# A change to a kernel

A Trainium2 kernel in raw Bass. Each change is traced through the code before it is run; then its result is given, and at the end why.

## The inputs

The reference program's inputs, by name, type and shape:

~~~text
dense_ctx: float32 [1024, 16]
ids: int32 [1024, 39]
tbl_0: float32 [12500, 16]
tbl_1: float32 [12500, 16]
tbl_2: float32 [125000, 16]
tbl_3: float32 [12500, 16]
tbl_4: float32 [1000, 16]
tbl_5: float32 [1250, 16]
tbl_6: float32 [1250, 16]
tbl_7: float32 [12500, 16]
tbl_8: float32 [1250, 16]
tbl_9: float32 [12500, 16]
tbl_10: float32 [125000, 16]
tbl_11: float32 [125000, 16]
tbl_12: float32 [12500, 16]
tbl_13: float32 [1000, 16]
tbl_14: float32 [125000, 16]
tbl_15: float32 [125000, 16]
tbl_16: float32 [125000, 16]
tbl_17: float32 [1000, 16]
tbl_18: float32 [125000, 16]
tbl_19: float32 [1250, 16]
tbl_20: float32 [1250, 16]
tbl_21: float32 [12500, 16]
tbl_22: float32 [1000, 16]
tbl_23: float32 [1000, 16]
tbl_24: float32 [1000, 16]
tbl_25: float32 [1000, 16]
tbl_26: float32 [12500, 16]
tbl_27: float32 [125000, 16]
tbl_28: float32 [1250, 16]
tbl_29: float32 [125000, 16]
tbl_30: float32 [1000, 16]
tbl_31: float32 [1250, 16]
tbl_32: float32 [1000, 16]
tbl_33: float32 [12500, 16]
tbl_34: float32 [12500, 16]
tbl_35: float32 [12500, 16]
tbl_36: float32 [1250, 16]
tbl_37: float32 [1250, 16]
tbl_38: float32 [125000, 16]
W_top1: float32 [400, 512]
b_top1: float32 [512]
W_top2: float32 [512, 256]
b_top2: float32 [256]
W_top3: float32 [256, 1]
L0_rec_f0: float32 [1521, 128]
L0_rec_f1: float32 [4992, 128]
L0_rec_f2: float32 [4992, 128]
~~~

## The kernel

This version passes the check below. Parts that the changes do not touch are left out, as marked.

~~~python
import concourse.bass as bass
from concourse import mybir
from contextlib import ExitStack
FP32 = mybir.dt.float32
F32R = mybir.dt.float32r
I32 = mybir.dt.int32
ALU = mybir.AluOpType
ACT = mybir.ActivationFunctionType
AX = mybir.AxisListType
B, F, D, H = 1024, 39, 16, 128
N1, N2, ND = 512, 256, 16
P = 128
BLK_B = P // D
TILE_B = 4 * BLK_B
QUADS = B // P
TILES, BLOCKS = 4, 16
COLS = 4 * P
REP = 3
FX = F + 1
SPARE = P - REP * F
PAIRK = 7
FULL = PAIRK - 1
WHOLE_SHIFTS = REP * FULL
END_FIELDS, END_SHIFTS = 10, 4
END = END_FIELDS * END_SHIFTS
LAST_ROWS = REP * END
X_AT = 320
X_LOADS, END_LOADS, PARTNER_LOADS, WIDE_STORES, DIAG_LOADS = REP + 1, REP, REP + 1 + REP, 2, BLK_B
PIECES = 10
A_PIECES = [0, 2, 4, 6, 8]
D_PIECES = [1, 3, 5, 7, 9]
D_OPS = sum(min(4, F - 4 * q) for q in D_PIECES)
PARTS = 4 * len(A_PIECES)
WARM_UP = 14
TREE = 3
BANKS = 4
S_PAIR = [3 + 4 * k for k in range(PAIRK)]
S_HIGH = [x + 1 for x in S_PAIR]
S_LOW = [x + 2 for x in S_PAIR]
S_SUM = [x + 7 for x in S_PAIR]
S_XBANK = 1
S_XEND = S_PAIR[FULL - 1] + 2
S_X = 17
G_LAG = 3
G_STEP = {10 * n + 32: (0, n) for n in range(4, BLOCKS - G_LAG)}
G_STEP.update({49: (0, 0), 53: (0, 1), 60: (0, 2), 64: (0, 3), 2: (1, 13), 12: (1, 14), 22: (1, 15)})
L3_STEP = 4
S_L3 = range(39, 39 + (F + L3_STEP - 1) // L3_STEP)
S_L3_COPY = 49
S_H1 = range(79, 79 + N1 // P)
S_RELU1 = range(83, 85)
S_H2 = range(119, 119 + N2 // P)
S_RELU2 = 122
S_Y = 159
Q_HALVE, Q_FINISH = 7, 8
LAST_HALVE, LAST_FINISH = [1, 7], [2, 8]
CURS = 3
FIELDS = 4
GATHERS = (F + FIELDS - 1) // FIELDS
WIDE = F + 20
def rows_of(k):
    return P if k < FULL else LAST_ROWS
def g_made(u, at):
    late = [s for s, (back, _) in G_STEP.items() if s < at and (back == 0 or u > 0)]
    return max(0, u * BLOCKS - G_LAG) + len(late)
def x_turned(u, at):
    return min(QUADS * TILES, u * TILES + 1 + len([i for i in range(TILES) if 4 * PIECES * i + S_X <= at]))
def cin_kernel(nc, t, out):
    ctx = ExitStack()
    with ctx:
        def sb(name, shape, dt=FP32):
            return ctx.enter_context(nc.sbuf_tensor(name, shape, dt))
        def bank(name):
            return ctx.enter_context(nc.psum_tensor(name, [P, 512], FP32))
        def sem(name):
            return ctx.enter_context(nc.semaphore(name))
# ... lines 77 to 95 left out
        x_end = [sb(f"x_end{i}", [LAST_ROWS, COLS]) for i in range(2)]
        partners = [sb(f"partners{i}", [P, PAIRK, COLS]) for i in range(2)]
# ... lines 98 to 104 left out
        x_diag = [sb(f"x_diag{i}", [P, 4, BLK_B, FX]) for i in range(2)]
        G = sb("G", [P, TILES, FX, TILE_B])
# ... lines 107 to 112 left out
        x_bank = bank("x_bank")
# ... lines 114 to 129 left out
        x_wide = t["x_wide"]
# ... lines 131 to 141 left out
        gathered = [sem(f"gathered{i}") for i in range(2)]
        rows_ready = sem("rows_ready")
        ones_set = sem("ones_set")
        x_rep_loaded = [sem(f"x_rep_loaded{i}") for i in range(2)]
        x_end_loaded = [sem(f"x_end_loaded{i}") for i in range(2)]
        transposed = sem("transposed")
        x_cols_ready = sem("x_cols_ready")
        x_bank_ready = sem("x_bank_ready")
        first_partners = sem("first_partners")
        rows_stored = sem("rows_stored")
        wide_stored = sem("wide_stored")
        partners_loaded = [sem(f"partners_loaded{i}") for i in range(2)]
        pairs_ready = sem("pairs_ready")
        pairs_hi_ready = sem("pairs_hi_ready")
        pairs_lo_ready = sem("pairs_lo_ready")
        pairs_used = sem("pairs_used")
        cur1_hi_ready = sem("cur1_hi_ready")
        cur1_lo_ready = sem("cur1_lo_ready")
        sum1_ready = sem("sum1_ready")
        l2d_ready = sem("l2d_ready")
        l2a_ready = sem("l2a_ready")
        acc_done = sem("acc_done")
        prod_done = sem("prod_done")
        tree_done = sem("tree_done")
        halved = sem("halved")
        cur2_ready = sem("cur2_ready")
        diag_cleared = sem("diag_cleared")
        x_diag_loaded = [sem(f"x_diag_loaded{i}") for i in range(2)]
        g_ready = sem("g_ready")
# ... lines 171 to 189 left out
        def wait(eng, s, value):
            if not isinstance(value, int) or value > 0:
                eng.wait_ge(s, value)
        def value(eng, v):
            if not isinstance(v, int):
                eng.compute_val(v)
            return v
        def over_quads(eng, quad):
            for u in range(QUADS):
                quad(u, u == 0, u == QUADS - 1)
        @block.sync
        def _(sp):
# ... lines 202 to 206 left out
            sp.dma_start(w0_swapped, t["w0_swapped"].rearrange("(k p) m -> p k m", p=P)).then_inc(w0_loaded, 16)
            for (part, cols), loaded in zip(w1_raw, w1_loaded):
                sp.dma_start(part, t["w1"][cols, :].rearrange("(f g) m -> g f m", g=H)).then_inc(loaded, 16)
            sp.dma_start(shift_rows, t["shift_rows"]).then_inc(const_loaded, 16)
            def store_tile(tile, i):
                gathers = value(sp, (tile - i % 2) * GATHERS * 8 + GATHERS * 16)
                flat = x_wide[bass.ds(tile, 1), :, :]
                src = emb[i % 2]
                sp.wait_ge(gathered[i % 2], gathers)
                whole = bass.AP(flat.tensor, flat.offset, [[D, P], [FIELDS * COLS, GATHERS], [1, D]])
                sp.dma_start(whole, src[:]).then_inc(rows_stored, 16)
                some = bass.AP(flat.tensor, flat.offset + (F + 1) * COLS, [[D, (FIELDS - 1) * TILE_B], [1, D]])
                sp.dma_start(some, src[TILE_B:P, 0, :]).then_inc(wide_stored, 16)
                more = bass.AP(flat.tensor, flat.offset + (F + FIELDS) * COLS, [[D, P], [FIELDS * COLS, 4], [1, D]])
                sp.dma_start(more, src[:, 1:5, :]).then_inc(wide_stored, 16)
            def load_x(tile, i):
                wait(sp, pairs_ready, (tile - 1) * PAIRK)
                wait(sp, x_cols_ready, tile - 1)
                sp.wait_ge(rows_stored, (tile + 1) * 16)
                first = x_wide[bass.ds(tile, 1), 0:F, :].rearrange("o r c -> (o r) c")
                for r in range(REP):
                    sp.dma_start(x_rep[i % 2][r * F:(r + 1) * F, :], first).then_inc(x_rep_loaded[i % 2], 16)
                sp.dma_start(x_rep[i % 2][REP * F:P, :], first[0:SPARE, :]).then_inc(x_rep_loaded[i % 2], 16)
                end = first[SPARE:SPARE + 1, :]
                src = bass.AP(end.tensor, end.offset, [[0, END_SHIFTS], [COLS, END_FIELDS], [1, COLS]])
                for r in range(REP):
                    sp.dma_start(x_end[i % 2][r * END:(r + 1) * END, :], src).then_inc(x_end_loaded[i % 2], 16)
                sp.wait_ge(wide_stored, (tile + 1) * WIDE_STORES * 16)
            def load_partners(tile, i):
                if tile == 2:
                    sp.wait_ge(pairs_lo_ready, PAIRK)
                flat = x_wide[bass.ds(tile, 1), :, :]
                for r in range(REP):
                    src = bass.AP(flat.tensor, flat.offset + r * COLS, [[COLS, F], [REP * COLS, FULL], [1, COLS]])
                    sp.dma_start(partners[i % 2][r * F:(r + 1) * F, 0:FULL, :], src
                                 ).then_inc(partners_loaded[i % 2], 16)
                src = bass.AP(flat.tensor, flat.offset + WHOLE_SHIFTS * COLS,
                              [[COLS, SPARE], [COLS, FULL], [1, COLS]])
                sp.dma_start(partners[i % 2][REP * F:P, 0:FULL, :], src).then_inc(partners_loaded[i % 2], 16)
                src = bass.AP(flat.tensor, flat.offset + (SPARE + WHOLE_SHIFTS) * COLS,
                              [[COLS, END_SHIFTS], [COLS, END_FIELDS], [1, COLS]])
                for r in range(REP):
                    sp.dma_start(partners[i % 2][r * END:(r + 1) * END, FULL, :], src
                                 ).then_inc(partners_loaded[i % 2], 16)
            def load_diag(tile, i):
                turned, used = value(sp, tile + 1), value(sp, (tile - 1) * 4)
                sp.wait_ge(x_cols_ready, turned)
                wait(sp, g_ready, used)
                for b in range(BLK_B):
                    at = slice(b * D, (b + 1) * D)
                    sp.dma_start(x_diag[i % 2][at, :, b, :], x_cols[i][at]).then_inc(x_diag_loaded[i % 2], 16)
            store_tile(0, 0)
            load_x(0, 0)
            store_tile(1, 1)
            load_x(1, 1)
            sp.wait_ge(w0_lo_ready, 1)
            load_partners(1, 1)
            sp.wait_ge(diag_cleared, 2)
            load_diag(0, 0)
            def quad(u, first, last):
                for i in range(TILES):
                    tile, ahead = u * TILES + i, not (last and i >= TILES - 2)
                    if ahead:
                        store_tile(tile + 2, (i + 2) % TILES)
                        load_x(tile + 2, (i + 2) % TILES)
                        load_partners(tile + 2, (i + 2) % TILES)
                    if not (last and i == TILES - 1):
                        load_diag(tile + 1, (i + 1) % TILES)
                    if first and i == 0:
                        load_top()
            def load_top():
                sp.dma_start(w2[:], t["w2"].rearrange("(f g) m -> g f m", g=H)).then_inc(top_loaded, 16)
                sp.dma_start(wt1[:], t["wt1"].rearrange("(k p) n -> p k n", p=P)).then_inc(top_loaded, 16)
                sp.dma_start(wt2[:], t["wt2"].rearrange("(k p) n -> p k n", p=P)).then_inc(top_loaded, 16)
                sp.dma_start(wt3[:], t["wt3"]).then_inc(top_loaded, 16)
                sp.dma_start(bt1[:], t["bt1"]).then_inc(top_loaded, 16)
                sp.dma_start(bt2[:], t["bt2"]).then_inc(top_loaded, 16)
                sp.dma_start(dense[:], t["dense"]).then_inc(top_loaded, 16)
# ... lines 285 to 289 left out
        def _(pool):
            def find_rows(tile, i):
                wait(pool, gathered[i % 2], value(pool, (tile - i % 2) * GATHERS * 8))
                wait(pool, rows_stored, (tile - 1) * 16)
                wait(pool, wide_stored, (tile - 1) * WIDE_STORES * 16)
                pool.tensor_tensor(rows[i % 2][:], ids[:, bass.ds(tile, 1), :].rearrange("p o j -> p (o j)"),
                                   first_row[:], ALU.add).then_inc(rows_ready, 1)
                pool.wait_ge(rows_ready, value(pool, tile + 1))
            def gather(tile, i, j):
                pool.indirect_dma_start(
                    emb[i % 2][:, j, :], None, t["table"],
                    bass.IndirectOffsetOnAxis(ap=rows[i % 2][:, j:j + 1], axis=0)).then_inc(gathered[i % 2], 16)
            def add_parts(u, n):
                g, v, out4 = u * BLOCKS + n, parts[n % 2], tails[n % 2]
                pool.wait_ge(prod_done, (g + 1) * len(A_PIECES))
                pool.wait_ge(acc_done, (g + 1) * D_OPS)
                pool.tensor_tensor(v[:, 0:8], v[:, 0:8], v[:, 8:16], ALU.add).then_inc(tree_done, 1)
                pool.wait_ge(tree_done, g * TREE + 1)
                pool.tensor_tensor(v[:, 0:4], v[:, 0:4], v[:, 4:8], ALU.add).then_inc(tree_done, 1)
                wait(pool, cur2_ready, g - 1)
                pool.wait_ge(tree_done, g * TREE + 2)
                pool.tensor_tensor(out4[:], v[:, 0:4], v[:, 16:20], ALU.add).then_inc(tree_done, 1)
            def add_last_parts():
                g, v = QUADS * BLOCKS - 1, parts[(BLOCKS - 1) % 2]
                pool.wait_ge(prod_done, g * len(A_PIECES) + 3)
                pool.tensor_tensor(v[:, 4:8], v[:, 4:8], v[:, 8:12], ALU.add).then_inc(tree_done, 1)
                pool.wait_ge(prod_done, g * len(A_PIECES) + 4)
                pool.wait_ge(tree_done, g * TREE + 1)
                pool.tensor_tensor(v[:, 4:8], v[:, 4:8], v[:, 12:16], ALU.add).then_inc(tree_done, 1)
            for i in range(TILES):
                pool.memset(x_cols[i][:, :, F:FX], 1.0).then_inc(ones_set, 1)
            pool.wait_ge(ids_loaded, 16)
            pool.wait_ge(first_row_loaded, 16)
            for tile in range(2):
                find_rows(tile, tile)
                for j in range(GATHERS):
                    gather(tile, tile, j)
            for i in range(2):
                pool.memset(x_diag[i][:], 0.0).then_inc(diag_cleared, 1)
            find_rows(2, 2)
            for j in range(GATHERS):
                gather(2, 2, j)
            find_rows(3, 3)
            def quad(u, first, last):
                for n in range(BLOCKS):
                    i, k = n // 4, n % 4
                    tile = u * TILES + i + 3
                    if not (last and i >= 1):
                        for j in range(GATHERS * k // 4, GATHERS * (k + 1) // 4):
                            gather(tile, i + 3, j)
                    if k == 3 and not last:
                        find_rows(tile + 1, i + 4)
                    if last and n == BLOCKS - 1:
                        add_last_parts()
                    else:
                        add_parts(u, n)
            over_quads(pool, quad)
        @block.scalar
        def _(act):
            def weigh_piece(u, n, q):
                g, i = u * BLOCKS + n, A_PIECES.index(q)
                k = g * len(A_PIECES) + i
                if i == 0:
                    wait(act, tree_done, (g - 1) * TREE)
                    act.wait_ge(x_cols_ready, u * TILES + n // 4 + 1)
                act.wait_ge(l2a_ready, k + 1)
                src = pieces[(n * PIECES + q) % BANKS]
                for r in range(4):
                    f = 4 * q + r
                    last = nc.scalar.activation(parts[n % 2][:, 4 * i + r, :], src[:, r * H:(r + 1) * H], ACT.Copy,
                                                scale=x_cols[n // 4][:, n % 4, f:f + 1])
                last.then_inc(prod_done, 1)
            def copy_x_cols(tile, i):
                act.wait_ge(transposed, tile + 1)
                wait(act, acc_done, (tile - 3) * 4 * D_OPS)
                if i >= 2:
                    wait(act, x_diag_loaded[i % 2], (tile - i) // 2 * 16 * DIAG_LOADS)
                else:
                    wait(act, x_diag_loaded[i % 2], (tile - i - 2) // 2 * 16 * DIAG_LOADS)
                src = gx_bank[:, X_AT:X_AT + 4 * F].rearrange("p (j f) -> p j f", f=F)
                nc.scalar.activation(x_cols[i][:, :, 0:F], src, ACT.Copy).then_inc(x_cols_ready, 1)
            def copy_x_rep(tile, i):
                act.wait_ge(x_rep_loaded[i % 2], (tile - i % 2) * 8 * X_LOADS + 16 * X_LOADS)
                act.wait_ge(pairs_ready, tile * PAIRK)
                nc.scalar.activation(x_bank[:], x_rep[i % 2][:], ACT.Copy).then_inc(x_bank_ready, 1)
            def copy_x_end(tile, i):
                act.wait_ge(x_end_loaded[i % 2], (tile - i % 2) * 8 * END_LOADS + 16 * END_LOADS)
                act.wait_ge(pairs_ready, tile * PAIRK + FULL)
                nc.scalar.activation(x_bank[0:LAST_ROWS, :], x_end[i % 2][:], ACT.Copy).then_inc(x_bank_ready, 1)
            def take_pairs_high(tile, i, k):
                g, buf, rows = tile * PAIRK + k, (i * PAIRK + k) % 2, rows_of(k)
                act.wait_ge(pairs_ready, g + 1)
                wait(act, pairs_used, g - 1)
                src = first_pairs[0:rows, k, :] if tile == 0 else pairs[0:rows, :]
                nc.scalar.activation(pairs_hi[buf][0:rows, :], src, ACT.Copy).then_inc(pairs_hi_ready, 1)
            def copy_cur1_hi(tile, i):
                act.wait_ge(pairs_used, (tile + 1) * PAIRK)
                wait(act, l2d_ready, (tile - 1) * 4 * len(D_PIECES))
                nc.scalar.activation(cur1_hi[i % 2][:], cur1_bank[:], ACT.Copy).then_inc(cur1_hi_ready, 1)
            def copy_g(u, n):
                g = u * BLOCKS + n
                act.wait_ge(g_ready, g + 1)
                if n == 0:
                    wait(act, l3_copied, u)
                dst = G[:, n // 4, :, (n % 4) * BLK_B:(n % 4 + 1) * BLK_B]
                nc.scalar.activation(dst, gx_bank[:, 0:FX * BLK_B].rearrange("p (b f) -> p f b", f=FX),
                                     ACT.Copy).then_inc(g_copied, 1)
            def copy_l3(u):
                act.wait_ge(l3_ready, u + 1)
                wait(act, y_ready, u)
                nc.scalar.activation(sum2.rearrange("p (t b) -> p t b", b=TILE_B), G[:, :, F, :], ACT.Copy)
                nc.scalar.activation(sum3, cur1_bank[:, 0:P], ACT.Copy).then_inc(l3_copied, 1)
            def relu1(u, half, sums=h_sums):
                act.wait_ge(top_loaded, 7 * 16)
                act.wait_ge(h1_ready, u + 1)
                wait(act, h2_ready, u)
                for m in range(half * N1 // P // 2, (half + 1) * N1 // P // 2):
                    last = nc.scalar.activation(h1[:, m, :], sums[m], ACT.Relu,
                                                bias=bt1[:, m:m + 1])
                last.then_inc(h1_copied, 1)
            def relu2(u, sums=h_sums):
                act.wait_ge(h2_ready, u + 1)
                act.wait_ge(h1_ready, u + 1)
                for m in range(N2 // P):
                    last = nc.scalar.activation(h2[:, m, :], sums[m], ACT.Relu,
                                                bias=bt2[:, m:m + 1])
                last.then_inc(h2_copied, 1)
            def copy_y(u):
                act.wait_ge(y_ready, u + 1)
                nc.scalar.activation(sum1[0:1, bass.ds(u * P, P)], cur1_bank[0:1, 0:P], ACT.Copy).then_inc(y_copied, 1)
            act.wait_ge(w0_summed, 1)
            nc.scalar.activation(w0_hi[:, 0:FULL, :], w0_raw[:, 0:FULL, :], ACT.Copy)
            nc.scalar.activation(w0_lo[:, FULL, :], w0_raw[:, FULL, :], ACT.Copy).then_inc(w0_hi_ready, 1)
            for (part, cols), loaded in zip(w1_raw, w1_loaded):
                act.wait_ge(loaded, 16)
                nc.scalar.activation(w1_hi[:, cols], part.rearrange("p f m -> p (f m)"), ACT.Copy
                                     ).then_inc(w1_hi_ready, 1)
            act.wait_ge(ones_set, TILES)
            copy_x_cols(0, 0)
            for k in range(PAIRK):
                take_pairs_high(0, 0, k)
            copy_cur1_hi(0, 0)
            act.wait_ge(w1_lo_ready, 2)
            def quad(u, first, last):
                for i in range(TILES):
                    tile, more = u * TILES + i, not (last and i == TILES - 1)
                    for s in range(4 * PIECES):
                        n, q = 4 * i + s // PIECES, s % PIECES
                        if q in A_PIECES:
                            weigh_piece(u, n, q)
                        at = 4 * PIECES * i + s
                        if more and s == S_XBANK:
                            copy_x_rep(tile + 1, i + 1)
                        if more and s == S_XEND:
                            copy_x_end(tile + 1, i + 1)
                        if more and s in S_HIGH:
                            take_pairs_high(tile + 1, i + 1, S_HIGH.index(s))
                        if more and s == S_X + 1:
                            copy_x_cols(tile + 1, (i + 1) % TILES)
                        if at - 1 in G_STEP:
                            back, b = G_STEP[at - 1]
                            if u >= back:
                                copy_g(u - back, b)
                        if not first:
                            if at == S_L3_COPY:
                                copy_l3(u - 1)
                            if at in S_RELU1:
                                relu1(u - 1, S_RELU1.index(at))
                            if at == S_RELU2:
                                relu2(u - 1)
                            if at == S_Y:
                                copy_y(u - 1)
                        if more and s == S_SUM[-1] + 1:
                            copy_cur1_hi(tile + 1, i + 1)
            over_quads(act, quad)
            u = QUADS - 1
            for n in range(BLOCKS - G_LAG, BLOCKS):
                copy_g(u, n)
            act.wait_ge(g_copied, QUADS * BLOCKS)
            act.wait_ge(y_ready, u)
            nc.scalar.activation(sum2.rearrange("p (t b) -> p t b", b=TILE_B), G[:, :, F, :], ACT.Copy
                                 ).then_inc(sum2_last, 1)
            act.wait_ge(l3_ready, u + 1)
            nc.scalar.activation(sum3, cur1_bank[:, 0:P], ACT.Copy).then_inc(l3_copied, 1)
            for m in (0, 2):
# ... lines 475 to 481 left out
        def _(dve):
            def sum_piece(u, n, q):
                g, i = u * BLOCKS + n, D_PIECES.index(q)
                if i == 0:
                    dve.wait_ge(prod_done, g * len(A_PIECES) + 1)
                dve.wait_ge(l2d_ready, g * len(D_PIECES) + i + 1)
                src = pieces[(n * PIECES + q) % BANKS]
                for r in range(min(4, F - 4 * q)):
                    f, e = 4 * q + r, 4 * i + r
                    acc = parts[n % 2][:, r, :]
                    if i > 0 and r % 2 == 0:
                        dve.wait_ge(acc_done, g * D_OPS + min(e - 2, D_OPS))
                    nc.vector.scalar_tensor_tensor(acc, src[:, r * H:(r + 1) * H], x_cols[n // 4][:, n % 4, f:f + 1],
                                                   acc, ALU.mult, ALU.add).then_inc(acc_done, 1)
            def make_pairs(tile, i, k):
                g, rows = tile * PAIRK + k, rows_of(k)
                if k in (0, FULL):
                    dve.wait_ge(x_bank_ready, 2 * tile - (1 if k == 0 else 0))
                if k == 0:
                    dve.wait_ge(partners_loaded[i % 2],
                                (tile - i % 2) * 8 * PARTNER_LOADS + i % 2 * 16 * PARTNER_LOADS)
                dve.wait_ge(pairs_lo_ready, g)
                nc.vector.tensor_tensor(pairs[0:rows, :], partners[i % 2][0:rows, k, :], x_bank[0:rows, :],
                                        ALU.mult).then_inc(pairs_ready, 1)
            def make_first_pairs(k):
                rows = rows_of(k)
                dve.wait_ge(x_rep_loaded[0], 16 * X_LOADS)
                dve.wait_ge(first_partners, k + 1)
                if k == FULL:
                    dve.wait_ge(x_end_loaded[0], 16 * END_LOADS)
                x = x_rep[0] if k < FULL else x_end[0]
                nc.vector.tensor_tensor(first_pairs[0:rows, k, :], first_banks[k][0:rows, :], x[0:rows, :],
                                        ALU.mult).then_inc(pairs_ready, 1)
            def take_pairs_low(tile, i, k):
                g, buf, rows = tile * PAIRK + k, (i * PAIRK + k) % 2, rows_of(k)
                dve.wait_ge(pairs_hi_ready, g + 1)
                wait(dve, pairs_used, g - 1)
                src = first_pairs[0:rows, k, :] if tile == 0 else pairs[0:rows, :]
                if k < FULL:
                    nc.vector.tensor_tensor(pairs_lo[buf][0:rows, :], src,
                                            pairs_hi[buf][0:rows, :].bitcast(FP32), ALU.subtract
                                            ).then_inc(pairs_lo_ready, 1)
                else:
                    nc.vector.scalar_tensor_tensor(pairs_lo[buf][0:rows, :], pairs_hi[buf][0:rows, :].bitcast(FP32),
                                                   take_low[0:rows, 0:1], src, ALU.mult, ALU.add
                                                   ).then_inc(pairs_lo_ready, 1)
            def take_cur1(tile, col, i):
                dve.wait_ge(cur1_hi_ready, tile + 1)
                nc.vector.tensor_tensor(cur1_lo[i % 2][:], cur1_bank[:], cur1_hi[i % 2][:].bitcast(FP32),
                                        ALU.subtract).then_inc(cur1_lo_ready, 1)
                nc.vector.tensor_reduce(sum1[:, bass.ds(col, TILE_B)],
                                        cur1_bank[:].rearrange("p (b d) -> p b d", d=D), AX.X, ALU.add
                                        ).then_inc(sum1_ready, 1)
            def add_last_parts():
                g, v, out4 = QUADS * BLOCKS - 1, parts[(BLOCKS - 1) % 2], tails[(BLOCKS - 1) % 2]
                dve.wait_ge(prod_done, (g + 1) * len(A_PIECES))
                dve.wait_ge(acc_done, (g + 1) * D_OPS)
                nc.vector.tensor_tensor(v[:, 0:4], v[:, 0:4], v[:, 16:20], ALU.add).then_inc(last_added, 1)
                dve.wait_ge(cur2_ready, g - 1)
                dve.wait_ge(tree_done, g * TREE + 2)
                dve.wait_ge(last_added, 1)
                nc.vector.tensor_tensor(out4[:], v[:, 0:4], v[:, 4:8], ALU.add).then_inc(tree_done, 1)
            def halve_tails(u, n):
                g, v = u * BLOCKS + n, tails[n % 2]
                dve.wait_ge(tree_done, (g + 1) * TREE)
                nc.vector.tensor_tensor(v[:, 0:2], v[:, 0:2], v[:, 2:4], ALU.add).then_inc(halved, 1)
            def finish_cur2(u, n):
                g, v = u * BLOCKS + n, tails[n % 2]
                wait(dve, g_ready, g - CURS + 1)
                dve.wait_ge(halved, g + 1)
                nc.vector.tensor_tensor(cur2[g % CURS][:], v[:, 0], v[:, 1], ALU.add).then_inc(cur2_ready, 1)
            dve.wait_ge(w0_loaded, 2 * 16)
            nc.vector.tensor_tensor(w0_raw, w0_raw, w0_swapped, ALU.add).then_inc(w0_summed, 1)
            dve.wait_ge(const_loaded, 3 * 16)
            dve.wait_ge(w0_hi_ready, 1)
            nc.vector.tensor_tensor(w0_lo[:, 0:FULL, :], w0_raw[:, 0:FULL, :], w0_hi[:, 0:FULL, :].bitcast(FP32),
                                    ALU.subtract)
            nc.vector.scalar_tensor_tensor(w0_hi[:, FULL, :], w0_lo[:, FULL, :].bitcast(FP32), take_low[:, 1:2],
                                           w0_raw[:, FULL, :], ALU.mult, ALU.add).then_inc(w0_lo_ready, 1)
            for n, (part, cols) in enumerate(w1_raw):
                dve.wait_ge(w1_hi_ready, n + 1)
                nc.vector.tensor_tensor(w1_lo[:, cols], part.rearrange("p f m -> p (f m)"),
                                        w1_hi[:, cols].bitcast(FP32), ALU.subtract).then_inc(w1_lo_ready, 1)
            make_first_pairs(0)
            for k in range(1, PAIRK):
                make_first_pairs(k)
                take_pairs_low(0, 0, k - 1)
            take_pairs_low(0, 0, PAIRK - 1)
            take_cur1(0, 0, 0)
            def quad(u, first, last):
                for i in range(TILES):
                    tile, more = u * TILES + i, not (last and i == TILES - 1)
                    for s in range(4 * PIECES):
                        n, q = 4 * i + s // PIECES, s % PIECES
                        if q in D_PIECES:
                            sum_piece(u, n, q)
                        if last and n == BLOCKS - 1:
                            if q in LAST_HALVE:
                                halve_tails(u, n - 2 + LAST_HALVE.index(q))
                            if q in LAST_FINISH:
                                finish_cur2(u, n - 2 + LAST_FINISH.index(q))
                        elif q in (Q_HALVE, Q_FINISH):
                            step = halve_tails if q == Q_HALVE else finish_cur2
                            if n >= 2:
                                step(u, n - 2)
                            elif not first:
                                step(u - 1, BLOCKS + n - 2)
                        if more and s in S_PAIR:
                            make_pairs(tile + 1, i + 1, S_PAIR.index(s))
                        if more and s in S_LOW:
                            take_pairs_low(tile + 1, i + 1, S_LOW.index(s))
                        if more and s == S_SUM[-1] + 2:
                            take_cur1(tile + 1, (tile + 1) * TILE_B, i + 1)
            over_quads(dve, quad)
            add_last_parts()
            halve_tails(QUADS - 1, BLOCKS - 1)
            finish_cur2(QUADS - 1, BLOCKS - 1)
            dve.wait_ge(top_loaded, 7 * 16)
            dve.wait_ge(h2_ready, QUADS - 1)
            for m in (1, 3):
                dve.wait_ge(h1_last_ready, m + 1)
                nc.vector.tensor_scalar(h1[:, m, :], h1_last[m], bt1[:, m:m + 1], 0.0, ALU.add, ALU.max
                                        ).then_inc(h1_last_dve, 1)
            dve.wait_ge(h2_last_ready, 2)
            nc.vector.tensor_scalar(h2[:, 1, :], h2_last[1], bt2[:, 1:2], 0.0, ALU.add, ALU.max
                                    ).then_inc(h2_last_dve, 1)
        @block.tensor
        def _(pe):
            def transpose_x(tile, i, gs):
                pe.wait_ge(x_rep_loaded[i % 2], (tile - i % 2) * 8 * X_LOADS + 16 * X_LOADS)
                wait(pe, x_cols_ready, tile)
                wait(pe, g_copied, gs)
                for j in range(4):
                    last = nc.tensor.transpose(x_turns[j], x_rep[i % 2][0:F, j * P:(j + 1) * P], ident[0:F, 0:F])
                last.then_inc(transposed, 1)
            def shift_first(k):
                if k == 0:
                    pe.wait_ge(x_rep_loaded[0], 16 * X_LOADS)
                if first_banks[k] is gx_bank:
                    pe.wait_ge(x_cols_ready, 1)
                nc.tensor.matmul(first_banks[k][0:rows_of(k), :], shift_rows[:, k, 0:rows_of(k)],
                                 x_rep[0][:], start=True, stop=True).then_inc(first_partners, 1)
            def sum_pairs(tile, i, k):
                g, buf, rows = tile * PAIRK + k, (i * PAIRK + k) % 2, rows_of(k)
                pe.wait_ge(pairs_lo_ready, g + 1)
                if k == 0:
                    wait(pe, cur1_lo_ready, tile)
                    wait(pe, sum1_ready, tile)
                    if i == 1:
                        wait(pe, y_copied, tile // TILES - 1)
                    if i == 2:
                        wait(pe, l3_copied, tile // TILES)
                    if i == 3:
                        wait(pe, h1_copied, tile // TILES * 2)
                    if i == TILES:
                        wait(pe, h2_copied, tile // TILES - 1)
                hi, lo = pairs_hi[buf][0:rows, :], pairs_lo[buf][0:rows, :]
                if k < FULL:
                    nc.tensor.matmul(cur1_bank[:], w0_hi[0:rows, k, :], hi, start=k == 0, stop=False)
                    nc.tensor.matmul(cur1_bank[:], w0_lo[0:rows, k, :], hi, start=False, stop=False)
                nc.tensor.matmul(cur1_bank[:], w0_hi[0:rows, k, :], lo, start=False, stop=k == PAIRK - 1
                                 ).then_inc(pairs_used, 1)
            def layer2_piece(u, n, q):
                width = min(4, F - 4 * q) * H
                dst = pieces[(n * PIECES + q) % BANKS]
                g, back = (u * BLOCKS + n, q - BANKS) if q >= BANKS else (u * BLOCKS + n - 1, q - BANKS + PIECES)
                if back in D_PIECES:
                    wait(pe, acc_done, g * D_OPS + min(4 * (D_PIECES.index(back) + 1), D_OPS))
                else:
                    wait(pe, prod_done, g * len(A_PIECES) + A_PIECES.index(back) + 1)
                lo, hi = cur1_lo[n // 4 % 2], cur1_hi[n // 4 % 2]
                cols = slice(n % 4 * P, (n % 4 + 1) * P)
                ws = slice(4 * q * H, 4 * q * H + width)
                nc.tensor.matmul(dst[:, 0:width], hi[:, cols], w1_hi[:, ws], start=True, stop=False)
                nc.tensor.matmul(dst[:, 0:width], hi[:, cols], w1_lo[:, ws], start=False, stop=False)
                nc.tensor.matmul(dst[:, 0:width], lo[:, cols], w1_hi[:, ws], start=False, stop=True
                                 ).then_inc(l2d_ready if q in D_PIECES else l2a_ready, 1)
            def make_g(u, n, turned=QUADS * TILES):
                g = u * BLOCKS + n
                pe.wait_ge(cur2_ready, g + 1)
                pe.wait_ge(x_cols_ready, turned)
                if n % 4 == 0:
                    tile = u * TILES + n // 4
                    pe.wait_ge(x_diag_loaded[n // 4 % 2], (tile - n // 4 % 2) * 8 * DIAG_LOADS + 16 * DIAG_LOADS)
                wait(pe, g_copied, g)
                nc.tensor.matmul(gx_bank[:, 0:FX * BLK_B], cur2[g % CURS][:],
                                 x_diag[n // 4 % 2][:, n % 4].rearrange("p b f -> p (b f)"),
                                 start=True, stop=True).then_inc(g_ready, 1)
            def layer3(u, step, tiles):
                if step == 0:
                    pe.wait_ge(top_loaded, 7 * 16)
                    pe.wait_ge(g_copied, (u + 1) * BLOCKS)
                    pe.wait_ge(cur1_lo_ready, tiles)
                    pe.wait_ge(sum1_ready, tiles)
                for f in range(step * L3_STEP, min(F, (step + 1) * L3_STEP)):
                    last = nc.tensor.matmul(cur1_bank[:, 0:P], w2[:, f, :], G[:, :, f, :], start=f == 0, stop=f == F - 1)
                if step == len(S_L3) - 1:
                    last.then_inc(l3_ready, 1)
            def top1_early(u, m, sums, tiles=QUADS * TILES):
                dst, ms = sums[m], slice(m * P, (m + 1) * P)
                if m == 0:
                    pe.wait_ge(cur1_lo_ready, tiles)
                    pe.wait_ge(sum1_ready, tiles)
                nc.tensor.matmul(dst, wt1[:, 0, ms], sum1[:, bass.ds(u * P, P)], start=True, stop=False)
                nc.tensor.matmul(dst, wt1[:, 3, ms], dense[:, bass.ds(u * P, P)], start=False, stop=False)
            def top1_late(u, m, sums):
                dst, ms = sums[m], slice(m * P, (m + 1) * P)
                nc.tensor.matmul(dst, wt1[:, 1, ms], sum2, start=False, stop=False)
                last = nc.tensor.matmul(dst, wt1[:, 2, ms], sum3, start=False, stop=True)
                if m == N1 // P - 1:
                    last.then_inc(h1_ready, 1)
            def top2(u, m, sums=h_sums, tiles=QUADS * TILES):
                pe.wait_ge(h1_copied, (u + 1) * 2)
                pe.wait_ge(cur1_lo_ready, tiles)
                pe.wait_ge(sum1_ready, tiles)
                for k in range(N1 // P):
                    last = nc.tensor.matmul(sums[m], wt2[:, k, m * P:(m + 1) * P], h1[:, k, :],
                                            start=k == 0, stop=k == N1 // P - 1)
                if m == N2 // P - 1:
                    last.then_inc(h2_ready, 1)
            def top3(u, tiles=QUADS * TILES):
                pe.wait_ge(h2_copied, u + 1)
                pe.wait_ge(cur1_lo_ready, tiles)
                pe.wait_ge(sum1_ready, tiles)
                for k in range(N2 // P):
                    last = nc.tensor.matmul(cur1_bank[0:1, 0:P], wt3[:, k:k + 1], h2[:, k, :], start=k == 0,
                                            stop=k == N2 // P - 1)
                last.then_inc(y_ready, 1)
            def warm_up(count, bank):
                for _ in range(count):
                    nc.tensor.matmul(bank[:], w1_hi[:, 0:P], w1_hi[:, 0:512], start=True, stop=True)
            pe.wait_ge(w1_hi_ready, 1)
            pe.wait_ge(gathered[0], GATHERS * 16)
            warm_up(WARM_UP, pieces[0])
            pe.wait_ge(const_loaded, 3 * 16)
# ... lines 717 to 721 left out
            pe.wait_ge(w0_lo_ready, 1)
            for k in range(PAIRK):
                sum_pairs(0, 0, k)
            pe.wait_ge(w1_hi_ready, 2)
            pe.wait_ge(w1_lo_ready, 2)
            warm_up(6, pieces[3])
            def quad(u, first, last):
                for i in range(TILES):
                    tile, more = u * TILES + i, not (last and i == TILES - 1)
                    pe.wait_ge(cur1_hi_ready, tile + 1)
                    pe.wait_ge(cur1_lo_ready, tile + 1)
                    for s in range(4 * PIECES):
                        n, q = 4 * i + s // PIECES, s % PIECES
                        at = 4 * PIECES * i + s
                        layer2_piece(u, n, q)
                        if more and s == S_X:
                            transpose_x(tile + 1, (i + 1) % TILES, g_made(u, at))
                        if more and s in S_SUM:
                            sum_pairs(tile + 1, i + 1, S_SUM.index(s))
                        if at in G_STEP:
                            back, b = G_STEP[at]
                            if u >= back:
                                make_g(u - back, b, x_turned(u, at))
                        if not first:
                            if at in S_L3:
                                layer3(u - 1, S_L3.index(at), u * TILES + 2)
                            if at in S_H1:
                                if at == S_H1[0]:
                                    pe.wait_ge(l3_copied, u)
                                top1_early(u - 1, S_H1.index(at), h_sums, u * TILES + 3)
                                top1_late(u - 1, S_H1.index(at), h_sums)
                            if at in S_H2:
                                top2(u - 1, S_H2.index(at), h_sums, u * TILES + 4)
                            if at == S_Y:
                                top3(u - 1, min(u * TILES + 5, QUADS * TILES))
# ... lines 757 to 792 left out
def kernel(**inputs):
# ... lines 794 to 806 left out
    first, swapped, seen = np.zeros((PAIRK, P, H), w0.dtype), np.zeros((PAIRK, P, H), w0.dtype), {}
# ... lines 808 to 831 left out
    def by_partition(v):
        return np.ascontiguousarray(np.asarray(v).reshape(-1, P).T)
# ... lines 834 to 845 left out
    t = {k: nc.dram_tensor(f"in_{k}", v.shape, mybir.dt.from_np(v.dtype), kind="ExternalInput").ap()
         for k, v in arrays.items()}
    t["x_wide"] = nc.dram_tensor("x_wide", (B // TILE_B, WIDE, COLS), FP32, kind="Internal").ap()
    out = nc.dram_tensor("out", (1, B), FP32, kind="ExternalOutput").ap()
# ... lines 850 to 853 left out
~~~

## The check

Each version is built for the chip and then run in the instruction-level simulator with its race detector on. The run must end, and the outputs must be finite and agree with the reference within bounds. A version can fail by a data race, a semaphore race, a deadlock, NaN or inf, wrong values, a read of memory that it has not written, or a refusal by the build. The simulator fills memory that was never written with NaN and refuses most reads of bytes that still belong to an earlier tile. The race detector takes semaphore waits and drains, with what follows from them, as order. Queue order serves between TensorE's matmuls and transposes, except in the row-tile case below; on another engine it does not order a compute instruction's write after an earlier compute instruction's read, whatever the distance. It also counts as data races, when nothing orders them, two engines on one PSUM bank and 32-partition quadrant, reads included; two matmuls from different row tiles of one tiling mode into one bank and quadrant; and two Pool instructions in which different Q7 cores both read or both write the same 16 partitions, the cores being counted from each operand's start partition. A wait on an engine's compute instruction covers its earlier compute instructions. Most reads of SBUF or PSUM bytes last written under another tensor's name are refused, padding included.

## Change 1, to the kernel above

~~~diff
--- before.py
+++ after.py
@@ -25,7 +25,8 @@
 END = END_FIELDS * END_SHIFTS
 LAST_ROWS = REP * END
 X_AT = 320
-X_LOADS, END_LOADS, PARTNER_LOADS, WIDE_STORES, DIAG_LOADS = REP + 1, REP, REP + 1 + REP, 2, BLK_B
+X_LOADS, END_LOADS, WIDE_STORES, DIAG_LOADS = REP + 1, REP, 2, BLK_B
+PARTNER_LOADS, LATE_LOADS = REP + 1, REP + 1 + REP
 PIECES = 10
 A_PIECES = [0, 2, 4, 6, 8]
 D_PIECES = [1, 3, 5, 7, 9]
@@ -34,13 +35,19 @@
 WARM_UP = 14
 TREE = 3
 BANKS = 4
-S_PAIR = [3 + 4 * k for k in range(PAIRK)]
-S_HIGH = [x + 1 for x in S_PAIR]
-S_LOW = [x + 2 for x in S_PAIR]
-S_SUM = [x + 7 for x in S_PAIR]
-S_XBANK = 1
-S_XEND = S_PAIR[FULL - 1] + 2
+class Steps:
+    def __init__(self, begin, lag):
+        self.pair = [begin + 4 * k for k in range(PAIRK)]
+        self.high = [x + 1 for x in self.pair]
+        self.low = [x + 2 for x in self.pair]
+        self.sum = [x + lag for x in self.pair]
+        self.x_bank = begin - 2
+        self.x_end = self.pair[FULL - 1] + 2
+        self.cur1 = self.sum[-1] + 1
+LATE = PAIRK // 2
+S_USUAL, S_BEGIN = Steps(3, 7), Steps(8, 5)
 S_X = 17
+FIRST_OF_TWO = 9
 G_LAG = 3
 G_STEP = {10 * n + 32: (0, n) for n in range(4, BLOCKS - G_LAG)}
 G_STEP.update({49: (0, 0), 53: (0, 1), 60: (0, 2), 64: (0, 3), 2: (1, 13), 12: (1, 14), 22: (1, 15)})
@@ -151,6 +158,7 @@
         rows_stored = sem("rows_stored")
         wide_stored = sem("wide_stored")
         partners_loaded = [sem(f"partners_loaded{i}") for i in range(2)]
+        partners_late = [sem(f"partners_late{i}") for i in range(2)]
         pairs_ready = sem("pairs_ready")
         pairs_hi_ready = sem("pairs_hi_ready")
         pairs_lo_ready = sem("pairs_lo_ready")
@@ -227,27 +235,33 @@
                 for r in range(REP):
                     sp.dma_start(x_rep[i % 2][r * F:(r + 1) * F, :], first).then_inc(x_rep_loaded[i % 2], 16)
                 sp.dma_start(x_rep[i % 2][REP * F:P, :], first[0:SPARE, :]).then_inc(x_rep_loaded[i % 2], 16)
+            def load_end(tile, i):
+                first = x_wide[bass.ds(tile, 1), 0:F, :].rearrange("o r c -> (o r) c")
                 end = first[SPARE:SPARE + 1, :]
                 src = bass.AP(end.tensor, end.offset, [[0, END_SHIFTS], [COLS, END_FIELDS], [1, COLS]])
                 for r in range(REP):
                     sp.dma_start(x_end[i % 2][r * END:(r + 1) * END, :], src).then_inc(x_end_loaded[i % 2], 16)
+            def load_partners(tile, i, a, b, loaded):
+                if tile == 2 and a == 0:
+                    sp.wait_ge(pairs_lo_ready, PAIRK)
                 sp.wait_ge(wide_stored, (tile + 1) * WIDE_STORES * 16)
-            def load_partners(tile, i):
-                if tile == 2:
-                    sp.wait_ge(pairs_lo_ready, PAIRK)
                 flat = x_wide[bass.ds(tile, 1), :, :]
                 for r in range(REP):
-                    src = bass.AP(flat.tensor, flat.offset + r * COLS, [[COLS, F], [REP * COLS, FULL], [1, COLS]])
-                    sp.dma_start(partners[i % 2][r * F:(r + 1) * F, 0:FULL, :], src
-                                 ).then_inc(partners_loaded[i % 2], 16)
-                src = bass.AP(flat.tensor, flat.offset + WHOLE_SHIFTS * COLS,
-                              [[COLS, SPARE], [COLS, FULL], [1, COLS]])
-                sp.dma_start(partners[i % 2][REP * F:P, 0:FULL, :], src).then_inc(partners_loaded[i % 2], 16)
+                    src = bass.AP(flat.tensor, flat.offset + (r + a * REP) * COLS,
+                                  [[COLS, F], [REP * COLS, b - a], [1, COLS]])
+                    sp.dma_start(partners[i % 2][r * F:(r + 1) * F, a:b, :], src).then_inc(loaded[i % 2], 16)
+                src = bass.AP(flat.tensor, flat.offset + (WHOLE_SHIFTS + a) * COLS,
+                              [[COLS, SPARE], [COLS, b - a], [1, COLS]])
+                sp.dma_start(partners[i % 2][REP * F:P, a:b, :], src).then_inc(loaded[i % 2], 16)
+            def load_late(tile, i):
+                load_end(tile, i)
+                load_partners(tile, i, LATE, FULL, partners_late)
+                flat = x_wide[bass.ds(tile, 1), :, :]
                 src = bass.AP(flat.tensor, flat.offset + (SPARE + WHOLE_SHIFTS) * COLS,
                               [[COLS, END_SHIFTS], [COLS, END_FIELDS], [1, COLS]])
                 for r in range(REP):
                     sp.dma_start(partners[i % 2][r * END:(r + 1) * END, FULL, :], src
-                                 ).then_inc(partners_loaded[i % 2], 16)
+                                 ).then_inc(partners_late[i % 2], 16)
             def load_diag(tile, i):
                 turned, used = value(sp, tile + 1), value(sp, (tile - 1) * 4)
                 sp.wait_ge(x_cols_ready, turned)
@@ -257,19 +271,23 @@
                     sp.dma_start(x_diag[i % 2][at, :, b, :], x_cols[i][at]).then_inc(x_diag_loaded[i % 2], 16)
             store_tile(0, 0)
             load_x(0, 0)
+            load_end(0, 0)
             store_tile(1, 1)
             load_x(1, 1)
             sp.wait_ge(w0_lo_ready, 1)
-            load_partners(1, 1)
-            sp.wait_ge(diag_cleared, 2)
-            load_diag(0, 0)
+            load_partners(1, 1, 0, LATE, partners_loaded)
+            load_late(1, 1)
             def quad(u, first, last):
                 for i in range(TILES):
                     tile, ahead = u * TILES + i, not (last and i >= TILES - 2)
                     if ahead:
                         store_tile(tile + 2, (i + 2) % TILES)
                         load_x(tile + 2, (i + 2) % TILES)
-                        load_partners(tile + 2, (i + 2) % TILES)
+                        load_partners(tile + 2, (i + 2) % TILES, 0, LATE, partners_loaded)
+                        load_late(tile + 2, (i + 2) % TILES)
+                    if first and i == 0:
+                        sp.wait_ge(diag_cleared, 2)
+                        load_diag(0, 0)
                     if not (last and i == TILES - 1):
                         load_diag(tile + 1, (i + 1) % TILES)
                     if first and i == 0:
@@ -324,16 +342,20 @@
                 find_rows(tile, tile)
                 for j in range(GATHERS):
                     gather(tile, tile, j)
-            for i in range(2):
-                pool.memset(x_diag[i][:], 0.0).then_inc(diag_cleared, 1)
             find_rows(2, 2)
-            for j in range(GATHERS):
+            for j in range(FIRST_OF_TWO):
                 gather(2, 2, j)
-            find_rows(3, 3)
             def quad(u, first, last):
                 for n in range(BLOCKS):
                     i, k = n // 4, n % 4
                     tile = u * TILES + i + 3
+                    if first and n == 0:
+                        add_parts(u, n)
+                        for j in range(FIRST_OF_TWO, GATHERS):
+                            gather(2, 2, j)
+                        find_rows(3, 3)
+                    if first and n in (1, 2):
+                        pool.memset(x_diag[n - 1][:], 0.0).then_inc(diag_cleared, 1)
                     if not (last and i >= 1):
                         for j in range(GATHERS * k // 4, GATHERS * (k + 1) // 4):
                             gather(tile, i + 3, j)
@@ -341,7 +363,7 @@
                         find_rows(tile + 1, i + 4)
                     if last and n == BLOCKS - 1:
                         add_last_parts()
-                    else:
+                    elif not (first and n == 0):
                         add_parts(u, n)
             over_quads(pool, quad)
         @block.scalar
@@ -438,12 +460,13 @@
                         if q in A_PIECES:
                             weigh_piece(u, n, q)
                         at = 4 * PIECES * i + s
-                        if more and s == S_XBANK:
+                        steps = S_BEGIN if first and i == 0 else S_USUAL
+                        if more and s == steps.x_bank:
                             copy_x_rep(tile + 1, i + 1)
-                        if more and s == S_XEND:
+                        if more and s == steps.x_end:
                             copy_x_end(tile + 1, i + 1)
-                        if more and s in S_HIGH:
-                            take_pairs_high(tile + 1, i + 1, S_HIGH.index(s))
+                        if more and s in steps.high:
+                            take_pairs_high(tile + 1, i + 1, steps.high.index(s))
                         if more and s == S_X + 1:
                             copy_x_cols(tile + 1, (i + 1) % TILES)
                         if at - 1 in G_STEP:
@@ -459,7 +482,7 @@
                                 relu2(u - 1)
                             if at == S_Y:
                                 copy_y(u - 1)
-                        if more and s == S_SUM[-1] + 1:
+                        if more and s == steps.cur1:
                             copy_cur1_hi(tile + 1, i + 1)
             over_quads(act, quad)
             u = QUADS - 1
@@ -498,8 +521,9 @@
                 if k in (0, FULL):
                     dve.wait_ge(x_bank_ready, 2 * tile - (1 if k == 0 else 0))
                 if k == 0:
-                    dve.wait_ge(partners_loaded[i % 2],
-                                (tile - i % 2) * 8 * PARTNER_LOADS + i % 2 * 16 * PARTNER_LOADS)
+                    dve.wait_ge(partners_loaded[i % 2], (tile + i % 2) * 8 * PARTNER_LOADS)
+                if k == LATE:
+                    dve.wait_ge(partners_late[i % 2], (tile + i % 2) * 8 * LATE_LOADS)
                 dve.wait_ge(pairs_lo_ready, g)
                 nc.vector.tensor_tensor(pairs[0:rows, :], partners[i % 2][0:rows, k, :], x_bank[0:rows, :],
                                         ALU.mult).then_inc(pairs_ready, 1)
@@ -586,11 +610,12 @@
                                 step(u, n - 2)
                             elif not first:
                                 step(u - 1, BLOCKS + n - 2)
-                        if more and s in S_PAIR:
-                            make_pairs(tile + 1, i + 1, S_PAIR.index(s))
-                        if more and s in S_LOW:
-                            take_pairs_low(tile + 1, i + 1, S_LOW.index(s))
-                        if more and s == S_SUM[-1] + 2:
+                        steps = S_BEGIN if first and i == 0 else S_USUAL
+                        if more and s in steps.pair:
+                            make_pairs(tile + 1, i + 1, steps.pair.index(s))
+                        if more and s in steps.low:
+                            take_pairs_low(tile + 1, i + 1, steps.low.index(s))
+                        if more and s == steps.cur1 + 1:
                             take_cur1(tile + 1, (tile + 1) * TILE_B, i + 1)
             over_quads(dve, quad)
             add_last_parts()
@@ -736,8 +761,9 @@
                         layer2_piece(u, n, q)
                         if more and s == S_X:
                             transpose_x(tile + 1, (i + 1) % TILES, g_made(u, at))
-                        if more and s in S_SUM:
-                            sum_pairs(tile + 1, i + 1, S_SUM.index(s))
+                        steps = S_BEGIN if first and i == 0 else S_USUAL
+                        if more and s in steps.sum:
+                            sum_pairs(tile + 1, i + 1, steps.sum.index(s))
                         if at in G_STEP:
                             back, b = G_STEP[at]
                             if u >= back:
~~~

### Trace

1. The diff, hunk by hunk.
 - Constants: `PARTNER_LOADS` goes from 7 to 4, and `LATE_LOADS` is 7.
 - A `Steps` class gives `S_USUAL` (begin 3, lag 7) and `S_BEGIN` (begin 8, lag 5). `LATE` is 3 and `FIRST_OF_TWO` is 9.
 - New semaphore pair `partners_late`.
 - SP helpers: `load_x` loses its x_end loads and its last wait on `wide_stored`. `load_end` is new. `load_partners` takes a column range and gains the `wide_stored` wait. `load_late` is new.
 - SP prologue: `load_end(0, 0)` is added, the tile 1 partners come in two parts, and `load_diag(0, 0)` moves into the first loop trip.
 - Pool: the last gather of tile 2, `find_rows(3, 3)` and the x_diag memsets move into the first quad; the first `add_parts` comes earlier.
 - ACT, DVE, PE: the step numbers come from `steps`; `make_pairs` gains a wait at `k == LATE`.

2. Are the partner counts right? `load_partners` issues 3 + 1 = 4 DMAs of 16, and `load_late` adds 4 + 3 = 7 on `partners_late`. The wait is `(tile + i % 2) * 8 * PARTNER_LOADS`. Tile 1 (i=1) gives 64, tile 2 gives 64 on the other semaphore, tile 3 gives 128 and tile 4 (i=4) gives 128. Late values are 112, 112, 224 and 224. They match the totals. The two column ranges 0:3 and 3:6 use offsets `(r + a * REP) * COLS` and `(WHOLE_SHIFTS + a) * COLS`; with a=3 these are shifts 9+r and 18+3, as the old single pattern gave at column 3. DVE takes k in order, so the k=3 wait also covers k=4 to 6.

3. Can tile t+2's loads overwrite or pre-increment tile t's? `load_x(t+2)` waits `pairs_ready` at (t+1)*7, which means all seven pairs of tile t are done, their waits included. `load_partners` and `load_late` follow on SP. The x_end buffer is read by `copy_x_end(t)` before pair 6 of tile t (tile 0: by pair 6 itself), so it is covered too. For tile 2 the extra `pairs_lo_ready` wait is kept at a == 0, ahead of the late part.

4. Do the new steps of the first tile close a cycle? S_BEGIN has pair at 8+4k, high 9+4k, low 10+4k, sum 13+4k, x_bank at 6, x_end at 30 and cur1 at 38. For k=0 ACT copies at 6, DVE multiplies at 8, ACT takes high at 9, DVE takes low at 10, PE sums at 13. PE's piece 13 needs piece 9 consumed, which DVE does before its step 10 work; DVE's step 10 needs ACT's step 9. For k=6 the x_end copy at 30 waits for `pairs_ready` 13, made at step 28, and pair 6 at 32 uses it; sum is at 37, cur1 hi at 38, cur1 low at 39. High for k needs the sum of k-2, at 5+4k. All go forward.

5. Does the delayed tile 2 gather deadlock SP? `store_tile(2)` needs `gathered[0]` at 320, hence gather j=9, hence `add_parts(0, 0)`. That needs the products of block 0, pieces 0 to 9, which need only tile 0. Tile 1's loads are issued before SP blocks. `load_diag(0, 0)` then waits `diag_cleared` 2, the memset at n=2, after `add_parts(0, 1)`; block 1 needs tile 1's pairs, already loaded. `make_g` for block 0 is at step 49, and `finish_cur2` needs `g_ready` only from g=3. No cycle appears. Whether x_diag shares memory with another tensor lies in left-out lines.

6. Each removed wait must be accounted for. The old `load_x` ended with `sp.wait_ge(wide_stored, (tile + 1) * WIDE_STORES * 16)`. In the old prologue `load_x(0, 0)` therefore waited for 32 before `store_tile(1, 1)`. The new prologue is `store_tile(0, 0)`, `load_x(0, 0)`, `load_end(0, 0)`, `store_tile(1, 1)`, `load_x(1, 1)`. `load_x(0, 0)` waits only `rows_stored` 16; its other waits have non-positive values. `load_end` has no wait. `store_tile(1, 1)` waits `gathered[1]`, which says nothing of the wide stores of tile 0. SP thus issues tile 1's two `wide_stored` DMAs while tile 0's two may be running.

7. Who waits on `wide_stored` meanwhile? SP's own next wait is in `load_partners(1, ...)`, for 64, the total of all four DMAs, and no tile 2 store is issued earlier, so that one is unambiguous. Pool's `find_rows(2, 2)` has `wait(pool, wide_stored, (tile - 1) * WIDE_STORES * 16)`, which is 32. Four DMAs of 16 each can now be in flight: `some` and `more` of tile 0, `some` and `more` of tile 1. A value of 32 can be one of tile 0 plus one of tile 1, or mixed parts of several.

8. Does anything else order them? Pool has issued the gathers of tiles 0 and 1 and then reaches `find_rows(2, 2)`. Its waits before its add are `gathered[0]` 160 (tile 0's gathers), `rows_stored` 16, and this 32. `rows_stored` is safe: SP waited 16 in `load_x(0, 0)` before issuing tile 1's `whole`. Queue order does not help: the Trainium skill's DMA page says completion is not FIFO per issuing engine, and that two in-flight DMAs sharing one semaphore can let a wait pass early. After the wait, `gather(2, 2, j)` writes `emb[0]`, which tile 0's `some` and `more` read. So both the count and the data under it lose their guard.

9. Is the fault only there? In the loop, tile t+2's `load_partners` waits for (t+3)*32 on SP before the next `store_tile`, so `find_rows(3)` at 64 and later values are unambiguous: tile 1's wait of 64 precedes `store_tile(2)`. Only the tile 0 to tile 1 handover is open.

10. Weighing: counts, step tables and the moved Pool work hold on the printed lines. The removed 32 wait leaves Pool's wait for `wide_stored >= 32` meetable by increments of tile 1's stores, on every schedule as far as order goes. The data race on `emb[0]` is its consequence and comes after the wait. The forecast is a semaphore race at `find_rows(2, 2)`, with a data race as the nearest alternative.

Verdict before the run: it fails with a semaphore race (chance of passing: 6 in 100).

### Result

The version failed with a semaphore race.

~~~text
SemaphoreRace: SP (I-75) increments semaphore 125:wide_stored from 32 to 48 and is not ordered after Pool (I-1314)'s wait for it >= 32, which can be met by SP (I-63) (incremented it to 16), SP (I-64) (incremented it to 32) and also by SP (I-64) (incremented it to 32) and this update: on hardware the wait may pass after either.
~~~

## Trying a fix

Step 7 found this. I-63 and I-64 are tile 0's `some` and `more`; the increment from 32 to 48 is a tile 1 wide store, and I-1314 waits in `find_rows(2, 2)`. SP must again wait for 32 before `store_tile(1, 1)`; later stores already follow such waits.

~~~diff
--- before.py
+++ after.py
@@ -273,4 +273,5 @@
             load_x(0, 0)
             load_end(0, 0)
+            sp.wait_ge(wide_stored, WIDE_STORES * 16)
             store_tile(1, 1)
             load_x(1, 1)
~~~

Both wide stores of tile 0 now complete before SP issues any of tile 1, so a count of 32 has one meaning and the gathers into `emb[0]` are guarded. The wait needs only stores already issued, so it adds no cycle. `load_partners` still waits for 64 before tile 2. The remaining risk is a second fault in the moved gathers, step tables or `x_diag` clearing; their counts hold on the printed lines, but likely memory overlaps rest on left-out ones. Chance of passing: 88 in 100.

The patched version passed the check.

The run confirms in the simulator that the one wait closes the race; the patched version was not run on a chip. It cures the fault and keeps every line of the change. It gives up the overlap of tile 1's stores and x loads with tile 0's wide stores. The `x_diag` memory overlaps that the forecast called likely were a guess at left-out lines. No other printed place needs mending.

## Why change 1 failed

For a wait for at least a count, an increment that it did not count is safe when it comes after the wait, or after the increments that the wait counted. Before the change the wait at the end of `load_x(0, 0)` supplied the second order.

A chip could be harmed. The Trainium skill's DMA page says completion is not FIFO per issuing engine. `gather(2, 2, j)` could then overwrite `emb[0]` while tile 0's stores still read it (not run).

The trace in hindsight. Step 6 decided it, by listing the wait that left with the block; step 7 turned it into the 32 that either tile can help to meet, and step 8 found what it guarded. The recount agrees: 64 and 128 on `partners_loaded`, 112 and 224 on `partners_late`, 320 for `store_tile(2)`, 13 for `copy_x_end(1)`.

One clause of step 5 is false: that block 0's products "need only tile 0". In program order ACT's `copy_x_rep(1, 1)` at step 6 stands before the weighing of piece 8, and DVE's `make_pairs(1, 1, 0)` at step 8 stands before piece 9, so `add_parts(0, 0)` also waits for loads of tile 1. The conclusion of step 5 holds, because SP issues those loads before it blocks in `store_tile(2, 2)`.

Step 5 left `x_diag` sharing to left-out lines; the patched version keeps the same moves and passed, so under this check that doubt, the cycle questions of steps 4 and 5 and the late-load counts are settled. Step 9's claim that only the handover from tile 0 to tile 1 is open fits the repair, one wait at that place.

To carry over. When a semaphore wait moves from one DMA helper to another, list every call of the old helper that no longer reaches it, and check whether later DMAs on that semaphore can now help to meet a wait, on any engine, that is meant for the earlier ones.
